# A change to a kernel

A Trainium2 kernel in raw Bass. Each change is traced through the code before it is run; then its result is given, and at the end why.

## The inputs

From the reference program:

~~~python
kernel_name = 'mk_perceiver_d2_seqx_r2_e4c3b0'
~~~

The reference program's inputs, by name, type and shape:

~~~text
x: float32 [1, 512, 512]
ctx_1024: float32 [1, 8192, 512]
mask_BxS2_bk0: bool [1, 8192]
mask_Bx1xSxS2_ik1: int32 [1, 1, 512, 8192]
L0_xattn_Wq: float32 [512, 512]
L0_xattn_bq: float32 [512]
L0_xattn_Wkv: float32 [1024, 512]
L0_xattn_bkv: float32 [1024]
L0_xattn_qn_w: float32 [32]
L0_xattn_qn_b: float32 [32]
L0_xattn_kn_w: float32 [32]
L0_xattn_kn_b: float32 [32]
L0_xattn_Wo: float32 [512, 512]
L0_xattn_bo: float32 [512]
L0_attn_w_qkv: float32 [512, 1536]
L0_attn_b_qkv: float32 [1536]
L0_attn_w_out: float32 [512, 512]
L0_attn_b_out: float32 [512]
L0_ffn_router: float32 [512, 8]
L0_ffn_W1: float32 [8, 512, 2048]
L0_ffn_W2: float32 [8, 2048, 512]
L1_xattn_Wq: float32 [512, 512]
L1_xattn_bq: float32 [512]
L1_xattn_Wk: float32 [512, 512]
L1_xattn_bk: float32 [512]
L1_xattn_Wv: float32 [512, 512]
L1_xattn_bv: float32 [512]
L1_xattn_Wo: float32 [512, 512]
L1_xattn_bo: float32 [512]
L1_attn_cantor_coords: float32 [1024]
L1_attn_Wq: float32 [512, 512]
L1_attn_Wk: float32 [512, 512]
L1_attn_Wv: float32 [512, 512]
L1_attn_Wo: float32 [512, 512]
L1_attn_bo: float32 [512]
L1_ffn_Wg: float32 [512, 8]
L1_ffn_W1: float32 [8, 512, 1024]
L1_ffn_W2: float32 [8, 1024, 512]
~~~

## The kernel

This version passes the check below. Parts that the changes do not touch are left out, as marked.

~~~python
from contextlib import ExitStack
import numpy as np
import concourse.bass as bass
from concourse import mybir
F32 = mybir.dt.float32
BF16 = mybir.dt.bfloat16
I32 = mybir.dt.int32
U8 = mybir.dt.uint8
ALU = mybir.AluOpType
ACT = mybir.ActivationFunctionType
AX = mybir.AxisListType
P = 128
D = 512
T = 512
NQ = T // P
DC = D // P
H = 16
HD = D // H
G = P // HD
S2 = 8192
KB = 512
NB = S2 // KB
KT_ = KB // P
E = 8
NR = 15
# ... lines 26 to 33 left out
C_N0, C_L0, C_N1, C_L1, C_NR, C_E, C_M = 0, 1, 32, 33, 64, 65, 81
def consts():
    p = np.arange(P)
# ... lines 37 to 42 stand in the diff
         "index": np.tile(p[:, None], (1, P)) * 1.0,
         "head_cols": (p[:, None] // HD == p[None, :] % G) / HD,
         "head_rows": (p[:, None] % HD == p[None, :] // HD) * 1.0,
         "pick": np.tile(pick[:, None], (1, P)), "rows": rows}
    return np.concatenate([c[k] for k in CONST], axis=1).astype(np.float32)
# ... lines 48 to 63 left out
    for _ in range(3):
        parts.append(a.astype(bf))
        a = a - parts[-1].astype(np.float32)
    return np.stack(parts, axis=-3)
class Attention:
    def __init__(self, name, wq, wk, wv, wo, bo, fixed=None, count=None, norm=False, row_mask=False):
        self.name, self.wq, self.wk, self.wv, self.wo, self.bo = name, wq, wk, wv, wo, bo
        self.fixed = fixed
# ... lines 72 to 89 left out
def wait_alone(eng, sem, value):
    eng.wait_ge(sem, value)
    eng.sem_inc(UNWAITED[0], 1)
def raised(nc, m, loops):
    fresh, m.fresh = m.fresh, []
    if not loops:
        return 0
    for j, sem in enumerate(fresh):
        (nc.gpsimd, nc.sync, nc.vector)[j % 3].sem_inc(sem, 1)
    nc.all_engine_barrier()
    return 1
# ... lines 101 to 118 left out
def active_blocks(nc, m, tag, flags, count, unmasked=None):
    steps_done, products_done, loaded = m.sem(tag + "_dve"), m.sem(tag + "_pe"), m.sem(tag + "_loaded")
    F, POS, LST, RF = m.small[0:NB, 80:81], m.small[0:NB, 82:83], m.small[0:NB, 84:84 + NB], m.small[:, 116:120]
    with nc.Block() as block:
        @block.sync
        def _(sp):
            if unmasked is None:
                sp.dma_start(m.CON[:, :, :], m.d["consts"].rearrange("p (k n) -> p k n", n=P)).then_inc(loaded, 16)
                sp.dma_start(m.KMW[0:NB, :], m.d["keymask"]).then_inc(loaded, 16)
                sp.wait_ge(loaded, 32)
                for t, src in ((m.VT[:, :, :], m.d["vectors"].rearrange("p (v c) -> p v c", c=4)),
                               (m.X[:, :, :], m.d["x"].rearrange("(t p) d -> p t d", p=P))):
                    sp.dma_start(t, src).then_inc(loaded, 16)
                sp.wait_ge(loaded, 64)
        @block.vector
        def _(dve):
# ... lines 135 to 168 left out
        def _(pe):
            t = nc.tensor
            k = 7
            if unmasked is not None:
# ... lines 173 to 176 left out
                for q in range(NQ):
                    t.matmul(m.bank[0][0:NB, 1 + q:2 + q], m.ones[:, 0:NB], RF[:, q:q + 1], start=False, stop=True,
                             skip_group_check=True)
# ... lines 180 to 190 left out
def normalise(nc, m, tag, L=None):
    steps_done, std_ready, transposed, copied = m.sem(tag + "_ln"), m.sem(tag + "_ln_sqrt"), m.sem(tag + "_ln_tr"), m.sem(tag + "_ln_xnt")
# ... lines 193 to 195 left out
    with nc.Block() as block:
        @block.sync
        def _(sp):
            if L is not None:
                for t, src, sem in ((m.WQ, L.wq, m.wq_loaded), (m.WK, L.wk, m.wkv_loaded), (m.WV, L.wv, m.wkv_loaded)):
                    sp.dma_start(t[:, :, :], m.d[src].rearrange("(c p) n -> p c n", p=P)).then_inc(sem, 16)
        @block.vector
        def _(dve):
            v = nc.vector
            for t in range(NQ):
                v.bn_stats(ST[:, 6 * t:6 * t + 6], m.X[:, t, :]).then_inc(steps_done, 1)
            dve.wait_ge(steps_done, 4)
            for t in range(NQ):
                v.bn_aggr(MV[:, 2 * t:2 * t + 2], ST[:, 6 * t:6 * t + 6]).then_inc(steps_done, 1)
            dve.wait_ge(steps_done, 8)
            v.tensor_scalar(SD, MV.rearrange("p (t k) -> p t k", k=2)[:, :, 1], 1e-5, None, ALU.add).then_inc(steps_done, 1)
            dve.wait_ge(std_ready, 1)
            v.reciprocal(SD, SD).then_inc(steps_done, 1)
            dve.wait_ge(steps_done, 10)
            for t in range(NQ):
                v.tensor_scalar(m.XN[:, t, :], m.X[:, t, :], MV[:, 2 * t:2 * t + 1], SD[:, t:t + 1],
                                ALU.subtract, ALU.mult).then_inc(steps_done, 1)
            for c in (0, 2):
                dve.wait_ge(transposed, c + 1)
                v.tensor_copy(m.XNT[:, c, :], m.bank[c][:, :]).then_inc(copied, 1)
        @block.scalar
        def _(act):
            act.wait_ge(steps_done, 9)
            nc.scalar.activation(SD, SD, ACT.Sqrt).then_inc(std_ready, 1)
            for c in (1, 3):
                act.wait_ge(transposed, c + 1)
                nc.scalar.activation(m.XNT[:, c, :], m.bank[c][:, :], ACT.Copy).then_inc(copied, 1)
            act.wait_ge(copied, DC)
        @block.tensor
        def _(pe):
            pe.wait_ge(steps_done, 14)
            for c in range(DC):
                for t in range(NQ):
                    last = nc.tensor.transpose(m.bank[c][:, t * P:(t + 1) * P], m.XN[:, t, c * P:(c + 1) * P], m.ident[:, :])
                last.then_inc(transposed, 1)
# ... lines 236 to 245 left out
def rows(g, n=HD):
    return slice(HD * g, HD * g + n)
def queries(nc, m, L):
    n = L.name
    steps_done, projected = m.sem(n + "_q_dve"), m.sem(n + "_q_pe")
# ... lines 251 to 331 left out
def row_maxima(nc, m, L):
    Q = queries(nc, m, L)
    m.fresh = []
# ... lines 335 to 363 left out
    B = raised(nc, m, dyn)
# ... lines 365 to 370 left out
    def load_context(eng, j, kbs):
        at = slice(L.count + 1 + j, L.count + 2 + j) if isinstance(j, int) else bass.ds(j + (L.count + 1), 1)
        b = eng.value_load(m.CTL[0:1, at], min_val=0, max_val=NB - 1)
        for kb in kbs:
            eng.dma_start(m.CT[:, :, kb * P:(kb + 1) * P],
                          m.d["ctx"][bass.ds(b, 1), :, :, kb * P:(kb + 1) * P].rearrange("a p c k -> (a p) c k")).then_inc(context_loaded[kb], 16)
    with nc.Block() as block:
        @block.sync
        def _(sp):
            nb = blocks_to_do(sp, m, L)
            def load_mask(j):
                b = sp.value_load(m.CTL[0:1, (bass.ds(j + (L.count + 1), 1) if not isinstance(j, int) else slice(j + L.count + 1, j + L.count + 2))],
                                  min_val=0, max_val=NB - 1)
                if L.row_mask:
                    sp.dma_start(m.MI[:, :, :], m.d["mask_q"][bass.ds(b, 1)].rearrange("a p t k -> (a p) t k")).then_inc(mask_loaded, 16)
                else:
                    sp.dma_start(m.KMW[:, :], m.d["keymask"][bass.ds(b, 1)].to_broadcast([P, KB // 4])).then_inc(mask_loaded, 16)
            def keep_keys(j, c):
                wait_alone(sp, keys_final, j * DC + c + 1 + B)
                sp.dma_start(m.KSAVE[one(j), :, c, :].rearrange("a p n -> (a p) n"), m.KF[:, c, :]).then_inc(keys_stored[c], 16)
            def keep_values(j, kb):
                wait_alone(sp, bank_read, j * NPROD + V_PROD + kb + 1 + B)
                sp.dma_start(m.VSAVE[one(j), :, kb, :].rearrange("a p n -> (a p) n"), m.V[:, kb, :]).then_inc(values_stored[kb], 16)
            if dyn:
                load_context(sp, 0, range(KT_))
                load_mask(0)
            else:
# ... lines 398 to 403 stand in the diff
                    keep_values(j, kb)
                for c in range(DC):
                    keep_keys(j, c)
            keep(0)
            def load_counted(i):
                with sp.If(i < NB // 4):
                    i4 = first_iterations(nc, i)
                    wait_alone(sp, counted, i * 4 * NQ + B)
                    for u in range(4):
                        sp.dma_start(m.COUNT[u], m.d["mask_q"][bass.ds(i4 * 4 + u, 1)].rearrange("a p t k -> (a p) t k")).then_inc(count_loaded[u], 16)
# ... lines 414 to 428 left out
        def _(pe):
# ... lines 430 to 525 left out
        def _(act):
# ... lines 527 to 689 left out
def shifts(nc, m, L):
    n = L.name
    steps_done, transposed, cleared, shifts_written = (m.sem(n + x) for x in ("_shift_dve", "_shift_tr", "_shift_zero", "_shift_copied"))
    m.wo_loaded = m.sem(n + "_wo")
    R, PART = m.small[:, 0:64], m.MXB
# ... lines 695 to 748 left out
    inverted, normalised, output_ready, x_added, chunk_ready = (m.sem(n + x) for x in ("_inv", "_norm", "_proj", "_x", "_biased"))
# ... lines 750 to 790 left out
def weighted_values(nc, m, L):
    M, O = shifts(nc, m, L), project_out(nc, m, L)
    m.fresh = []
    n = L.name + "_pv"
    mask_loaded, scores_ready, exp_ready, product_done, sum_taken = (m.sem(n + x) for x in ("_mask", "_scores", "_exp", "_product", "_psum"))
    added_up, bias_ready, sum_zeroed = (m.sem(n + x) for x in ("_acc", "_bias", "_zeroed"))
    keys_loaded = [m.sem(f"{n}_keys{c}") for c in range(DC)]
    steps = [(c, k) for c in range(DC) for k in range(KT_)]
# ... lines 799 to 803 left out
    B = raised(nc, m, dyn)
    with nc.Block() as block:
        @block.sync
        def _(sp):
            nb = blocks_to_do(sp, m, L)
            def load_mask(j):
                b = sp.value_load(m.CTL[0:1, (bass.ds(j + (L.count + 1), 1) if not isinstance(j, int) else slice(j + L.count + 1, j + L.count + 2))],
                                  min_val=0, max_val=NB - 1)
# ... lines 812 to 837 left out
        def _(pe):
            nb = blocks_to_do(pe, m, L)
            t = nc.tensor
            def times_values(i, s):
# ... lines 842 to 846 left out
                for g in range(G):
                    h = G * c + g
                    last = t.matmul(m.bank[6 + c % 2][rows(g), q0:q1], m.V[:, kt[k], HD * h:HD * h + HD],
                                    m.PE_[:, s % NP, g, q0:q1], start=k == 0, stop=k == KT_ - 1,
                                    skip_group_check=not dyn)
# ... lines 852 to 917 left out
        def _(pool):
            M.gpsimd(pool)
            O.gpsimd(pool)
        @block.scalar
        def _(act):
            nb = blocks_to_do(act, m, L)
            a = nc.scalar
            def exponentials(i, s):
                c, k = steps[s]
                q0, q1 = L.queries_of[kt[k]]
                act.wait_ge(product_done, i * NS + max(0, s - NP + 1) + B)
                act.wait_ge(sum_taken, i * NS + max(0, s - NP + 1) + B)
                for half in range(2):
                    act.wait_ge(scores_ready, (i * NS + s) * 2 + half + 1 + B)
                    a.activation(m.PE_[:, s % NP, 2 * half:2 * half + 2, q0:q1], m.pair[(2 * s + half) % 3][:, :, q0:q1],
                                 ACT.Exp).then_inc(exp_ready, 1)
            def body(i):
                for s in range(NS):
                    exponentials(i, s)
            M.scalar(act)
            over_blocks(act, L, nb, body)
            O.scalar(act)
        @block.vector
        def _(dve):
            nb = blocks_to_do(dve, m, L)
            v = nc.vector
            def bias(i, kb):
                dve.wait_ge(mask_loaded, i * 16 + 16 + B)
                if L.row_mask:
                    v.scalar_tensor_tensor(m.MBK[:, kb, :], m.MI[:, kb, :], 1.0, m.RNROW[:, :],
                                           ALU.is_equal, ALU.mult).then_inc(bias_ready, 1)
                else:
                    ks = slice(kb * P, (kb + 1) * P)
                    v.tensor_scalar(m.KEYROW[:, ks], m.KM[:, ks], m.rows[:, 0:1], m.rows[:, 1:2],
                                    ALU.mult, ALU.add).then_inc(bias_ready, 1)
            def body(i):
                def add_up(c):
                    dve.wait_ge(product_done, i * NS + KT_ * c + KT_ + B)
                    if dyn:
                        dve.wait_ge(added_up, i * DC + c + B)
                        v.tensor_tensor(m.OACC[:, c, :], m.OACC[:, c, :], m.bank[6 + c % 2], ALU.add).then_inc(added_up, 1)
                    else:
                        v.tensor_copy(m.OACC[:, c, :], m.bank[6 + c % 2]).then_inc(added_up, 1)
                for s, (c, k) in enumerate(steps):
# ... lines 962 to 965 left out
                    dve.wait_ge(exp_ready, (i * NS + s) * 2 + 2 + B)
# ... lines 967 to 970 left out
                    else:
                        v.tensor_tensor(dst, dst, m.PE_[:, s % NP, :, q0:q1], ALU.add).then_inc(sum_taken, 1)
# ... lines 973 to 982 left out
            over_blocks(dve, L, nb, body)
            O.vector(dve)
def attention(nc, m, L):
# ... lines 986 to 994 stand in the diff
    T1, T2 = s[:, 96:128], s[:, 128:160]
    MM = [s[:, 160:164], s[:, 164:168]]
    IX, AA, BB = s[:, 168:172], s[:, 172:176], s[:, 176:180]
    SM = s[:, 180:212]
    NE, RD, CU = s[0:E, 212:213], s[0:E, 213:214], s[0:E, 214:215]
    LE = s[0:E, 216:232]
    RK = s[:, 232:264]
    def r3(x):
        return x.rearrange("p (t e) -> p t e", e=E)
# ... lines 1004 to 1023 stand in the diff
            m.steps = 0
            def do(ins):
                m.steps += 1
                ins.then_inc(steps_done, 1)
                dve.wait_ge(steps_done, m.steps)
            dve.wait_ge(products_done, 1)
            do(v.tensor_copy(LG, m.bank[0][:, 0:32]))
            if probs:
# ... lines 1032 to 1034 left out
                dve.wait_ge(exp_ready, 1)
# ... lines 1036 to 1039 left out
            for k in range(2):
# ... lines 1041 to 1044 left out
                do(v.tensor_reduce(IX, r3(T2), AX.X, ALU.min))
                do(v.tensor_tensor(r3(ONE[k]), ramp8, bc(IX), ALU.is_equal))
                if k == 0:
# ... lines 1048 to 1054 stand in the diff
                do(v.reciprocal(BB, AA))
# ... lines 1056 to 1088 stand in the diff
            pe.wait_ge(router_loaded, 16)
            for q in range(NQ):
                for d in range(DC):
                    last = t.matmul(m.bank[0][:, E * q:E * q + E], m.XNT[:, d, q * P:(q + 1) * P], m.WR[:, d, :],
                                    start=d == 0, stop=d == DC - 1)
# ... lines 1094 to 1104 stand in the diff
            t.matmul(m.bank[4][:, 0:E], RD.to_broadcast([E, P]), m.before[0:E, 0:E], start=True, stop=True)
# ... lines 1106 to 1245 stand in the diff
                    for k in range(NF):
# ... lines 1247 to 1277 stand in the diff
        m.d = d
        m.mark = {}
        def sb(name, shape, dt=F32):
            return ctx.enter_context(nc.sbuf_tensor(name, shape, dt))
        m.open_sems, m.fresh = [], []
        def sem(name):
            m.open_sems.append(nc.alloc_semaphore(name=name))
            m.fresh.append(m.open_sems[-1])
            return m.open_sems[-1]
# ... lines 1287 to 1290 left out
        m.sem = sem
        m.X, m.XN, m.XNT = sb("X", [P, NQ, D]), sb("XN", [P, NQ, D]), sb("XNT", [P, DC, T])
        m.BIG = sb("BIG", [P, 8 * DC * KB])
        m.KF, m.CT, m.V = sb("KF", [P, DC, KB]), sb("CT", [P, DC, KB]), sb("V", [P, KT_, D])
# ... lines 1295 to 1302 stand in the diff
        m.COUNT = [big(2 + k).bitcast(I32).rearrange("p (q n) -> p q n", q=NQ) for k in range(4)]
        rest = 6 * DC * KB
        m.JUNK = m.BIG[:, rest:rest + 2 * KB].bitcast(BF16).rearrange("p (b n) -> p b n", n=KB)
# ... lines 1306 to 1312 left out
        m.MI, m.MB = m.MASK[:, 0].bitcast(I32), m.MASK[:, 1]
# ... lines 1314 to 1319 left out
        m.CON, m.VT = sb("CON", [P, len(CONST), P]), sb("VT", [P, len(VEC), 4])
        m.IDB, m.ONEB, m.PICK = (sb(x, [P, P], BF16) for x in ("IDB", "ONEB", "PICK"))
        m.KMW, m.KBIAS = sb("KM", [P, KB // 4], I32), sb("KBIAS", [P, KT_])
# ... lines 1323 to 1341 stand in the diff
        attention(nc, m, Attention("L0x", "L0x_wq", "L0x_wk", "L0x_wv", "L0x_wo", 0, count=C_N0, norm=True))
        layer_done()
# ... lines 1344 to 1351 stand in the diff
        layer_done()
# ... lines 1353 to 1360 stand in the diff
            def _(sp):
                sp.dma_start(out.rearrange("(t p) d -> p t d", p=P), m.X[:, :, :]).then_inc(stored, 16)
                sp.wait_ge(stored, 16)
        layer_done()
def laid_out(i):
# ... lines 1366 to 1375 left out
    d["L0x_wq"], d["L0x_wk"], d["L0x_wv"], d["L0x_wo"] = a["L0_xattn_Wq"].T, wkv[:D].T, wkv[D:].T, a["L0_xattn_Wo"].T
    w = a["L0_attn_w_qkv"]
    d["L0a_wq"], d["L0a_wk"], d["L0a_wv"], d["L0a_wo"] = w[:, :D], w[:, D:2 * D], w[:, 2 * D:], a["L0_attn_w_out"]
# ... lines 1379 to 1386 stand in the diff
           "zero": np.zeros(D, np.float32)}
    for x in ("qn_w", "qn_b", "kn_w", "kn_b"):
        vec[x] = np.tile(a[f"L0_xattn_{x}"], D // HD)
# ... lines 1390 to 1406 left out
~~~

## The check

Each version is built for the chip and then run in the instruction-level simulator with its race detector on. The run must end, and the outputs must be finite and agree with the reference within bounds. A version can fail by a data race, a semaphore race, a deadlock, NaN or inf, wrong values, a read of memory that it has not written, or a refusal by the build. The simulator fills memory that was never written with NaN and refuses most reads of bytes that still belong to an earlier tile.

## Change 1, to the kernel above

~~~diff
--- before.py
+++ after.py
@@ -37,6 +37,7 @@
     pick = (p % HD == 3) * 1.0
     rows = np.zeros((P, P))
     rows[:, 0], rows[:, 1] = -NEG * pick, np.where(pick > 0, NEG, 1.0)
+    rows[:, HD:2 * HD] = p[:, None] % HD == p[None, :HD]
     c = {"ident": np.eye(P), "group_mean": (p[:, None] // HD == p[None, :] // HD) / HD,
          "before": (p[:, None] < p[None, :]) * 1.0, "upto": (p[:, None] <= p[None, :]) * 1.0,
          "ones": np.ones((P, P)), "ramp": np.tile(p[None, :], (P, 1)) * 1.0,
@@ -398,6 +399,11 @@
                 sp.dma_start(m.MB[:, :, :], m.d["biases"][L.fixed, 0]).then_inc(mask_loaded, 16)
                 for j in range(BIAS_PARTS[L.fixed]):
                     sp.dma_start(m.MBF[j], m.d["bias_parts"][L.fixed, :, j]).then_inc(m.bias_loaded, 16)
+                if L.fixed == 0:
+                    slots_cleared = m.sem(n + "_slots")
+                    for table in (m.XS, m.YS):
+                        sp.dma_start(table[:, :], m.d["zeros"].to_broadcast(list(table.shape))).then_inc(slots_cleared, 16)
+                    sp.wait_ge(slots_cleared, 32)
                 return
             def keep(j):
                 for kb in range(KT_):
@@ -986,9 +992,19 @@
     normalise(nc, m, L.name, L)
     row_maxima(nc, m, L)
     weighted_values(nc, m, L)
-def route(nc, m, tag, router, probs):
-    parts_ready, rest_ready = m.sem(tag + "_parts12"), m.sem(tag + "_rests")
-    router_loaded, steps_done, products_done, exp_ready = m.sem(tag + "_router"), m.sem(tag + "_rt_dve"), m.sem(tag + "_rt_pe"), m.sem(tag + "_rt_act")
+def mixture(nc, m, tag, router, w1, w2, F, RS, probs, relu2):
+    NF = F // KB
+    XTRA = RS - P
+    steps_done, products_done, exp_ready, router_loaded = (m.sem(tag + x) for x in ("_rt_dve", "_rt_pe", "_rt_act", "_router"))
+    scattered, gathered = m.sem(tag + "_scattered"), [m.sem(f"{tag}_gathered{j}") for j in range(2 * NQ)]
+    m.fresh = []
+    w1_loaded, w2_loaded, hidden_ready, w2_used = ([m.sem(f"{tag}_{x}_{k}") for k in range(NF)] for x in ("w1", "w2", "h", "used"))
+    rows_loaded, transposed, tokens_copied = (m.sem(tag + x) for x in ("_rows", "_tr", "_tokens"))
+    activated, hidden_copied, extra_ready, extra_copied = (m.sem(tag + x) for x in ("_sigmoid", "_act", "_extra", "_extra_in"))
+    extra_summed, output_copied, extra_output_copied = (m.sem(tag + x) for x in ("_folded", "_yout", "_yextra"))
+    output_stored, extra_stored = m.sem(tag + "_ystored"), m.sem(tag + "_xstored")
+    B = raised(nc, m, True)
+    x_added = m.sem(tag + "_xadd")
     s = m.small
     LG = s[:, 0:32]
     ONE = [s[:, 32:64], s[:, 64:96]]
@@ -1004,20 +1020,22 @@
     def bc(x):
         return x.unsqueeze(2).to_broadcast([P, NQ, E])
     ramp8 = m.ramp[:, 0:E].unsqueeze(1).to_broadcast([P, NQ, E])
-    def second_part(act):
-        act.wait_ge(rest_ready, 1)
-        nc.scalar.activation(m.XP[1], m.PS[:, :, :], ACT.Copy).then_inc(parts_ready, 1)
+    GW = m.GW[:, :].rearrange("p (t k) -> p t k", k=2)
+    GS = m.GS[:, :].rearrange("p (t k) -> p t k", k=2)
+    slot = [m.BIG[:, k * DC * KB:(k + 1) * DC * KB].rearrange("p (c n) -> p c n", c=DC) for k in range(8)]
+    W1, W2 = slot[0:NF], slot[NF:2 * NF]
+    ROWS, ROWSX = m.CT[:, 0, :], m.CT[0:XTRA, 1, :]
+    XE = m.KF[:, :, :].rearrange("p c n -> p (c n)")[:, 0:DC * RS].rearrange("p (c n) -> p c n", n=RS)
+    EX = m.V[:, :, :].rearrange("p c n -> p (c n)")[:, 0:8 * RS].rearrange("p (a b n) -> p a b n", a=2, b=2)
+    HS = m.PB[:, :, :, :].rearrange("p a b n -> p (a b n)")[:, 0:4 * NF * RS].rearrange("p (a n) -> p a n", n=RS)
+    Y, YX4, YX = m.PS[:, 0, :], m.PS[:, 1, :], m.PS[0:XTRA, 2, :]
+    GY = m.ACC[:, :, :, :].rearrange("p a c n -> p (a c) n")
+    hidden = [m.pair[j][:, :, 0:2 * RS] for j in range(2)]
+    tokens = m.pair[2][:, :, 0:2 * RS]
+    YB, YXB = m.bank[6], m.bank[7]
+    slots = (NR + 1) * RS
+    XS, YS = (t[0:slots, :].rearrange("(r s) d -> r s d", s=RS) for t in (m.XS, m.YS))
     with nc.Block() as block:
-        @block.sync
-        def _(sp):
-            sp.dma_start(m.WR[:, :, :], m.d[router].rearrange("(c p) e -> p c e", p=P)).then_inc(router_loaded, 16)
-        @block.gpsimd
-        def _(pool):
-            R = m.PS[:, :, :]
-            pool.wait_ge(parts_ready, 1)
-            nc.gpsimd.tensor_tensor(R, m.XN[:, :, :], m.XP[0], ALU.subtract).then_inc(rest_ready, 1)
-            pool.wait_ge(parts_ready, 2)
-            nc.gpsimd.tensor_tensor(m.XP[2], R, m.XP[1], ALU.subtract).then_inc(rest_ready, 1)
         @block.vector
         def _(dve):
             v = nc.vector
@@ -1048,7 +1066,36 @@
                     do(v.scalar_tensor_tensor(T1, ONE[0], LOWEST, LG, ALU.mult, ALU.add))
             do(v.tensor_tensor(SM, ONE[0], ONE[1], ALU.add))
             m.mark["selected"] = m.steps
-            GW = m.GW[:, :].rearrange("p (t k) -> p t k", k=2)
+            if not probs:
+                do(v.tensor_tensor(AA, MM[1], MM[0], ALU.subtract))
+                m.mark["exp"] = m.steps
+            dve.wait_ge(products_done, 2)
+            do(v.tensor_copy(NE, m.bank[2][0:E, 0:1]))
+            do(v.tensor_scalar(RD, NE, float(RS), None, ALU.is_gt))
+            for k in range(2, -(-T // RS)):
+                do(v.scalar_tensor_tensor(RD, NE, float(RS * k), RD, ALU.is_gt, ALU.add))
+            m.mark["rounds"] = m.steps
+            do(v.tensor_copy(RK, m.bank[1][:, 0:32]))
+            do(v.tensor_scalar(T2, RK, float(RS), None, ALU.is_ge))
+            do(v.scalar_tensor_tensor(r3(RK), ramp8, float(RS), r3(RK), ALU.mult, ALU.add))
+            dve.wait_ge(products_done, 3)
+            do(v.tensor_scalar(CU, m.bank[3][0:E, 0:1], float(E), None, ALU.add))
+            do(v.tensor_scalar(LE, m.ramp[0:E, 0:16], CU, None, ALU.is_ge))
+            m.mark["of_round"] = m.steps
+            do(v.tensor_scalar(T1[:, 0:E], m.bank[4][:, 0:E], float(RS), float(RS * (E - 1)), ALU.mult, ALU.add))
+            do(v.scalar_tensor_tensor(T1[:, 0:E], m.ramp[:, 0:E], -float(RS), T1[:, 0:E], ALU.mult, ALU.add))
+            do(v.tensor_tensor(r3(T2), r3(T2), T1[:, 0:E].unsqueeze(1).to_broadcast([P, NQ, E]), ALU.mult))
+            do(v.tensor_tensor(RK, RK, T2, ALU.add))
+            for k in range(2):
+                do(v.tensor_tensor(T2, RK, ONE[k], ALU.mult))
+                do(v.tensor_reduce(GS[:, :, k], r3(T2), AX.X, ALU.add))
+            do(v.tensor_copy(m.GSI[:, :], m.GS[:, :]))
+            m.mark["slots"] = m.steps
+            do(v.tensor_scalar(m.CTL[0:1, C_NR:C_NR + 1], m.bank[5][0:1, 0:1], float(E), None, ALU.add))
+            do(v.tensor_copy(m.CTL[0:1, C_E:C_E + E], m.ramp[0:1, 0:E]))
+            dve.wait_ge(products_done, 4)
+            do(v.tensor_copy(m.CTL[0:1, C_E + E:C_E + 16], m.bank[6][0:1, E:16]))
+            m.mark["listed"] = m.steps
             if probs:
                 do(v.tensor_tensor(AA, MM[0], MM[1], ALU.add))
                 do(v.tensor_scalar(AA, AA, 1e-8, None, ALU.add))
@@ -1056,33 +1103,119 @@
                 do(v.tensor_tensor(GW[:, :, 0], MM[0], BB, ALU.mult))
                 do(v.tensor_tensor(GW[:, :, 1], MM[1], BB, ALU.mult))
             else:
-                do(v.tensor_tensor(AA, MM[1], MM[0], ALU.subtract))
-                m.mark["exp"] = m.steps
                 dve.wait_ge(exp_ready, 1)
                 do(v.tensor_scalar(BB, AA, 1.0, None, ALU.add))
                 do(v.reciprocal(BB, BB))
                 do(v.tensor_copy(GW[:, :, 0], BB))
                 do(v.tensor_tensor(GW[:, :, 1], AA, BB, ALU.mult))
-            dve.wait_ge(products_done, 2)
-            do(v.tensor_copy(NE, m.bank[2][0:E, 0:1]))
-            do(v.tensor_scalar(RD, NE, 0.0, None, ALU.is_gt))
-            for k in range(1, NQ):
-                do(v.scalar_tensor_tensor(RD, NE, float(P * k), RD, ALU.is_gt, ALU.add))
-            m.mark["rounds"] = m.steps
-            do(v.tensor_copy(RK, m.bank[1][:, 0:32]))
-            dve.wait_ge(products_done, 3)
-            do(v.tensor_copy(CU, m.bank[3][0:E, 0:1]))
-            do(v.tensor_scalar(LE, m.ramp[0:E, 0:16], CU, None, ALU.is_ge))
-            m.mark["of_round"] = m.steps
-            do(v.tensor_scalar(T1[:, 0:E], m.bank[4][:, 0:E], float(P), None, ALU.mult))
-            do(v.tensor_tensor(r3(RK), r3(RK), T1[:, 0:E].unsqueeze(1).to_broadcast([P, NQ, E]), ALU.add))
-            GS = m.GS[:, :].rearrange("p (t k) -> p t k", k=2)
-            for k in range(2):
-                do(v.tensor_tensor(T2, RK, ONE[k], ALU.mult))
-                do(v.tensor_reduce(GS[:, :, k], r3(T2), AX.X, ALU.add))
-            do(v.tensor_copy(m.CTL[0:1, C_NR:C_NR + 1], m.bank[5][0:1, 0:1]))
-            dve.wait_ge(products_done, 4)
-            do(v.tensor_copy(m.CTL[0:1, C_E:C_E + 16], m.bank[6][0:1, 0:16]))
+            nr = dve.value_load(m.CTL[0:1, C_NR:C_NR + 1], min_val=0, max_val=NR)
+            dve.wait_ge(transposed, 1 + B)
+            v.tensor_copy(XE[:, :, :].rearrange("p (a c) n -> p a (c n)", a=2), tokens).then_inc(tokens_copied, 1)
+            with dve.Fori(0, NR) as i:
+                with dve.If(i < nr):
+                    for k in range(NF):
+                        out = HS[:, 4 * k:4 * k + 4, :].rearrange("p (a b) n -> p a (b n)", a=2)
+                        ex = EX[:, k % 2]
+                        if relu2:
+                            dve.wait_ge(hidden_ready[k], i + 1 + B)
+                            v.tensor_scalar(ex, hidden[k % 2], 0.0, None, ALU.max).then_inc(activated, 1)
+                            dve.wait_ge(activated, i * NF + k + 1 + B)
+                            v.tensor_tensor(out, ex, ex, ALU.mult).then_inc(hidden_copied, 1)
+                        else:
+                            dve.wait_ge(activated, i * NF + k + 1 + B)
+                            v.tensor_tensor(out, ex, hidden[k % 2], ALU.mult).then_inc(hidden_copied, 1)
+                    dve.wait_ge(transposed, i + 2 + B)
+                    v.tensor_copy(XE[:, :, :].rearrange("p (a c) n -> p a (c n)", a=2), tokens).then_inc(tokens_copied, 1)
+                    if XTRA:
+                        dve.wait_ge(extra_ready, i + 1 + B)
+                        v.tensor_copy(YX4, YXB).then_inc(extra_copied, 1)
+                        dve.wait_ge(extra_stored, i * 16 + B)
+                        dve.wait_ge(extra_summed, i + 1 + B)
+                        v.tensor_copy(YX, YXB[0:XTRA, :]).then_inc(extra_output_copied, 1)
+            for q in range(NQ):
+                for k in range(2):
+                    j = 2 * q + k
+                    dve.wait_ge(gathered[j], 16)
+                    if k:
+                        dve.wait_ge(x_added, j)
+                    v.scalar_tensor_tensor(m.X[:, q, :], GY[:, j, :], m.GW[:, j:j + 1], m.X[:, q, :],
+                                           ALU.mult, ALU.add).then_inc(x_added, 1)
+            dve.wait_ge(x_added, 2 * NQ)
+        @block.sync
+        def _(sp):
+            sp.dma_start(m.WR[:, :, :], m.d[router].rearrange("(c p) e -> p c e", p=P)).then_inc(router_loaded, 16)
+            def load_w1(e, k):
+                sp.dma_start(W1[k], m.d[w1][e, k].rearrange("a p c n -> (a p) c n")).then_inc(w1_loaded[k], 16)
+            def load_w2(e, k):
+                sp.dma_start(W2[k], m.d[w2][e, k].rearrange("a p c n -> (a p) c n")).then_inc(w2_loaded[k], 16)
+            def load_rows(r):
+                sp.dma_start(ROWS, XS[r, 0:P, :].rearrange("a s d -> (a s) d")).then_inc(rows_loaded, 16)
+                if XTRA:
+                    sp.dma_start(ROWSX, XS[r, P:RS, :].rearrange("a s d -> (a s) d")).then_inc(rows_loaded, 16)
+            for k in range(NF):
+                load_w1(slice(0, 1), k)
+            for k in range(NF):
+                load_w2(slice(0, 1), k)
+            sp.wait_ge(scattered, 2 * NQ * 16)
+            load_rows(slice(0, 1))
+            sp.wait_ge(steps_done, m.mark["listed"])
+            nr = sp.value_load(m.CTL[0:1, C_NR:C_NR + 1], min_val=0, max_val=NR)
+            with sp.Fori(0, NR) as i:
+                with sp.If(i < nr):
+                    wait_alone(sp, transposed, i + 1 + B)
+                    load_rows(bass.ds(i + 1, 1))
+                    with sp.If(i + 1 < nr):
+                        e = bass.ds(sp.value_load(m.CTL[0:1, bass.ds(i + (C_E + 1), 1)], min_val=0, max_val=E - 1), 1)
+                        for k in range(NF):
+                            wait_alone(sp, hidden_ready[k], i + 1 + B)
+                            load_w1(e, k)
+                        for k in range(NF):
+                            wait_alone(sp, w2_used[k], i + 1 + B)
+                            load_w2(e, k)
+            wait_alone(sp, rows_loaded, nr * (32 if XTRA else 16) + (32 if XTRA else 16) + B)
+        @block.gpsimd
+        def _(pool):
+            pool.wait_ge(steps_done, m.mark["slots"])
+            for q in range(NQ):
+                for k in range(2):
+                    j = 2 * q + k
+                    nc.gpsimd.indirect_dma_start(m.XS[:, :], bass.IndirectOffsetOnAxis(ap=m.GSI[:, j:j + 1], axis=0),
+                                                 m.XN[:, q, :], None).then_inc(scattered, 16)
+            pool.wait_ge(steps_done, m.mark["listed"])
+            nr = pool.value_load(m.CTL[0:1, C_NR:C_NR + 1], min_val=0, max_val=NR)
+            if XTRA:
+                wait_alone(pool, extra_stored, nr * 16 + B)
+            wait_alone(pool, output_stored, nr * 16 + B)
+            for q in range(NQ):
+                for k in range(2):
+                    j = 2 * q + k
+                    nc.gpsimd.indirect_dma_start(GY[:, j, :], None, m.YS[:, :],
+                                                 bass.IndirectOffsetOnAxis(ap=m.GSI[:, j:j + 1], axis=0)).then_inc(gathered[j], 16)
+            pool.wait_ge(gathered[2 * NQ - 1], 16)
+        @block.scalar
+        def _(act):
+            act.wait_ge(steps_done, m.mark["exp"])
+            if probs:
+                nc.scalar.activation(LG, LG, ACT.Exp).then_inc(exp_ready, 1)
+            else:
+                nc.scalar.activation(AA, AA, ACT.Exp).then_inc(exp_ready, 1)
+            act.wait_ge(steps_done, m.mark["listed"])
+            nr = act.value_load(m.CTL[0:1, C_NR:C_NR + 1], min_val=0, max_val=NR)
+            with act.Fori(0, NR) as i:
+                with act.If(i < nr):
+                    if not relu2:
+                        for k in range(NF):
+                            act.wait_ge(hidden_ready[k], i + 1 + B)
+                            act.wait_ge(hidden_copied, i * NF + max(0, k - 1) + B)
+                            nc.scalar.activation(EX[:, k % 2], hidden[k % 2], ACT.Sigmoid).then_inc(activated, 1)
+                    act.wait_ge(output_stored, i * 16 + B)
+                    act.wait_ge(w2_used[NF - 1], i + 1 + B)
+                    nc.scalar.activation(Y, YB, ACT.Copy).then_inc(output_copied, 1)
+                    wait_alone(act, output_copied, i + 1 + B)
+                    act.dma_start(YS[bass.ds(i, 1), 0:P, :].rearrange("a s d -> (a s) d"), Y).then_inc(output_stored, 16)
+                    if XTRA:
+                        wait_alone(act, extra_output_copied, i + 1 + B)
+                        act.dma_start(YS[bass.ds(i, 1), P:RS, :].rearrange("a s d -> (a s) d"), YX).then_inc(extra_stored, 16)
         @block.tensor
         def _(pe):
             t = nc.tensor
@@ -1094,11 +1227,11 @@
             last.then_inc(products_done, 1)
             pe.wait_ge(steps_done, m.mark["selected"])
             for q in range(NQ):
+                last = t.matmul(m.bank[2][0:E, 0:1], r3(SM)[:, q, :], m.ones[:, 0:1], start=q == 0, stop=q == NQ - 1)
+            for q in range(NQ):
                 for b in range(q + 1):
-                    t.matmul(m.bank[1][:, E * q:E * q + E], (m.before if b == q else m.ones)[:, :], r3(SM)[:, b, :],
-                             start=b == 0, stop=b == q)
-            for q in range(NQ):
-                last = t.matmul(m.bank[2][0:E, 0:1], r3(SM)[:, q, :], m.ones[:, 0:1], start=q == 0, stop=q == NQ - 1)
+                    last = t.matmul(m.bank[1][:, E * q:E * q + E], (m.before if b == q else m.ones)[:, :], r3(SM)[:, b, :],
+                                    start=b == 0, stop=b == q)
             last.then_inc(products_done, 1)
             pe.wait_ge(steps_done, m.mark["rounds"])
             t.matmul(m.bank[3][0:E, 0:1], m.upto[0:E, 0:E], RD, start=True, stop=True)
@@ -1106,140 +1239,17 @@
             t.matmul(m.bank[5][0:1, 0:1], RD, m.ones[0:E, 0:1], start=True, stop=True).then_inc(products_done, 1)
             pe.wait_ge(steps_done, m.mark["of_round"])
             t.matmul(m.bank[6][0:1, 0:16], m.ones[0:E, 0:1], LE, start=True, stop=True).then_inc(products_done, 1)
-        @block.scalar
-        def _(act):
-            nc.scalar.activation(m.XP[0], m.XN[:, :, :], ACT.Copy).then_inc(parts_ready, 1)
-            if not probs:
-                second_part(act)
-            act.wait_ge(steps_done, m.mark["exp"])
-            if probs:
-                nc.scalar.activation(LG, LG, ACT.Exp).then_inc(exp_ready, 1)
-                second_part(act)
-            else:
-                nc.scalar.activation(AA, AA, ACT.Exp).then_inc(exp_ready, 1)
-def experts(nc, m, tag, w1, w2, F, relu2):
-    m.fresh = []
-    NF = F // KB
-    w1_loaded, w2_loaded = ([m.sem(f"{tag}_{w}_{k}") for k in range(NF)] for w in ("w1", "w2"))
-    token_hots_ready, weight_hots_ready, gather_ready, tokens_copied = (m.sem(tag + x) for x in ("_token_of_slot", "_weight_of_slot", "_gather", "_gathered"))
-    hidden_ready, hidden_copied, output_copied, scatter_ready = (m.sem(tag + x) for x in ("_h", "_act", "_yout", "_scatter"))
-    x_added, transposed, transposes_copied, output_ready, activated, slots_moved = (m.sem(tag + x) for x in ("_xadd", "_tr", "_trout", "_used", "_exp", "_dve"))
-    slot = [m.BIG[:, k * DC * KB:(k + 1) * DC * KB].rearrange("p (c n) -> p c n", c=DC) for k in range(8)]
-    W1, W2 = slot[0:4], slot[4:8]
-    DG, DW, XE = m.KF, m.V, m.CT[:, 0, :]
-    DGB = m.KF[:, :, 3 * P:4 * P].bitcast(BF16)[:, :, 0:P]
-    HT = m.PB[:, :, :, :].rearrange("p a b (c n) -> p (a b c) n", n=P)
-    HS = HT[:, 0:4 * NF, :]
-    EX = m.MI[:, :, :].bitcast(F32)
-    HR = m.MB
-    row = [m.CT[:, c, :].bitcast(BF16) for c in (1, 3)]
-    DT, WS, Y, YP = row[0][:, 0:T], m.small[:, 0:1], m.CT[:, 2, :], [row[1][:, 0:D], row[1][:, D:2 * D], row[0][:, T:T + D]]
-    weight_ready, parts_ready, rest_ready = m.sem(tag + "_weight"), m.sem(tag + "_yparts"), m.sem(tag + "_yrest")
-    B = raised(nc, m, True)
-    with nc.Block() as block:
-        @block.sync
-        def _(sp):
-            nr = sp.value_load(m.CTL[0:1, C_NR:C_NR + 1], min_val=0, max_val=NR)
-            with sp.Fori(0, NR) as i:
-                with sp.If(i < nr):
-                    e = sp.value_load(m.CTL[0:1, bass.ds(i + C_E, 1)], min_val=0, max_val=E - 1)
-                    for k in range(NF):
-                        wait_alone(sp, hidden_ready, i * NF + B)
-                        sp.dma_start(W1[k], m.d[w1][bass.ds(e, 1), :, k * KB:(k + 1) * KB].rearrange("a (c p) n -> p (a c) n", p=P)).then_inc(w1_loaded[k], 16)
-                    for k in range(NF):
-                        wait_alone(sp, output_ready, i * NF + B)
-                        sp.dma_start(W2[k], m.d[w2][bass.ds(e, 1), k * KB:(k + 1) * KB, :].rearrange("a (c p) n -> p (a c) n", p=P)).then_inc(w2_loaded[k], 16)
-        @block.vector
-        def _(dve):
-            v = nc.vector
-            nr = dve.value_load(m.CTL[0:1, C_NR:C_NR + 1], min_val=0, max_val=NR)
-            def token_hots(i):
-                for q in range(NQ):
-                    for k in range(2):
-                        j = 2 * q + k
-                        last = v.tensor_scalar(DG[:, q, P * k:P * k + P], m.ramp[:, :], m.GS[:, j:j + 1], None, ALU.is_equal)
-                last.then_inc(token_hots_ready, 1)
-                dve.wait_ge(token_hots_ready, i * 2 + 1 + B)
-                v.tensor_tensor(DGB, DG[:, :, 0:P], DG[:, :, P:2 * P], ALU.add).then_inc(token_hots_ready, 1)
-            def weight_hots(i):
-                for q in range(NQ):
-                    for k in range(2):
-                        j = 2 * q + k
-                        last = v.tensor_scalar(DW[:, q, P * k:P * k + P], m.ramp[:, :], m.GS[:, j:j + 1], m.GW[:, j:j + 1],
-                                               ALU.is_equal, ALU.mult)
-                last.then_inc(weight_hots_ready, 1)
-                dve.wait_ge(weight_hots_ready, i * 2 + 1 + B)
-                v.tensor_tensor(DW[:, :, 2 * P:3 * P], DW[:, :, 0:P], DW[:, :, P:2 * P], ALU.add).then_inc(weight_hots_ready, 1)
-                v.tensor_scalar(m.GS[:, :], m.GS[:, :], float(P), None, ALU.subtract).then_inc(slots_moved, 1)
-            token_hots(0)
-            weight_hots(0)
-            dve.wait_ge(gather_ready, 1 + B)
-            v.tensor_copy(XE, m.bank[1][:, :]).then_inc(tokens_copied, 1)
-            with dve.Fori(0, NR) as i:
-                with dve.If(i < nr):
-                    dve.wait_ge(gather_ready, i + 1 + B)
-                    dve.wait_ge(slots_moved, i + 1 + B)
-                    dve.wait_ge(token_hots_ready, i * 2 + 2 + B)
-                    token_hots(i + 1)
-                    for k in range(NF):
-                        hb = m.bank[2 + k % 2][:, :]
-                        out = HS[:, 4 * k:4 * k + 4, :].rearrange("p a n -> p (a n)")
-                        if relu2:
-                            dve.wait_ge(hidden_ready, i * NF + k + 1 + B)
-                            v.tensor_scalar(HR[:, k, :], hb, 0.0, None, ALU.max).then_inc(activated, 1)
-                            dve.wait_ge(activated, i * NF + k + 1 + B)
-                            v.tensor_tensor(out, HR[:, k, :], HR[:, k, :], ALU.mult).then_inc(hidden_copied, 1)
-                        else:
-                            dve.wait_ge(activated, i * NF + k + 1 + B)
-                            v.tensor_tensor(out, EX[:, k, :], hb, ALU.mult).then_inc(hidden_copied, 1)
-                    dve.wait_ge(transposed, i + 1 + B)
-                    dve.wait_ge(scatter_ready, i * NQ + B)
-                    v.tensor_reduce(WS, m.bank[1][:, :], AX.X, ALU.add).then_inc(weight_ready, 1)
-                    v.tensor_scalar(DT, m.bank[1][:, :], 0.0, None, ALU.is_gt).then_inc(transposes_copied, 1)
-                    dve.wait_ge(weight_hots_ready, i * 2 + 2 + B)
-                    weight_hots(i + 1)
-                    dve.wait_ge(output_ready, (i + 1) * NF + B)
-                    dve.wait_ge(weight_ready, i + 1 + B)
-                    v.tensor_scalar(YP[0], m.bank[0][:, :], WS, None, ALU.mult).then_inc(parts_ready, 1)
-                    v.tensor_scalar(Y, m.bank[0][:, :], WS, None, ALU.mult).then_inc(output_copied, 1)
-                    dve.wait_ge(output_copied, i + 1 + B)
-                    dve.wait_ge(parts_ready, i * 3 + 1 + B)
-                    v.tensor_tensor(Y, Y, YP[0], ALU.subtract).then_inc(rest_ready, 1)
-                    dve.wait_ge(rest_ready, i + 1 + B)
-                    v.tensor_copy(YP[1], Y).then_inc(parts_ready, 1)
-                    dve.wait_ge(parts_ready, i * 3 + 2 + B)
-                    v.tensor_tensor(YP[2], Y, YP[1], ALU.subtract).then_inc(parts_ready, 1)
-                    dve.wait_ge(gather_ready, i + 2 + B)
-                    dve.wait_ge(hidden_ready, i * NF + NF + B)
-                    v.tensor_copy(XE, m.bank[1][:, :]).then_inc(tokens_copied, 1)
-                    dve.wait_ge(x_added, i * NQ + B)
-                    for q in range(NQ):
-                        dve.wait_ge(scatter_ready, i * NQ + q + 1 + B)
-                        v.tensor_tensor(m.X[:, q, :], m.X[:, q, :], m.bank[4 + q][:, :], ALU.add).then_inc(x_added, 1)
-            wait_alone(dve, x_added, nr * NQ + B)
-        @block.scalar
-        def _(act):
-            if relu2:
-                return
-            nr = act.value_load(m.CTL[0:1, C_NR:C_NR + 1], min_val=0, max_val=NR)
-            with act.Fori(0, NR) as i:
-                with act.If(i < nr):
-                    for k in range(NF):
-                        act.wait_ge(hidden_ready, i * NF + k + 1 + B)
-                        nc.scalar.activation(EX[:, k, :], m.bank[2 + k % 2][:, :], ACT.Sigmoid).then_inc(activated, 1)
-        @block.tensor
-        def _(pe):
-            t = nc.tensor
+            def transposes(i):
+                pe.wait_ge(rows_loaded, i * (32 if XTRA else 16) + (32 if XTRA else 16) + B)
+                for d in range(DC):
+                    out = tokens[:, d // 2, (d % 2) * RS:(d % 2) * RS + RS]
+                    last = t.transpose(out[:, 0:P], ROWS[:, d * P:(d + 1) * P], m.ident[:, :])
+                    if XTRA:
+                        last = t.transpose(out[:, P:RS], ROWSX[:, d * P:(d + 1) * P], m.ident[0:XTRA, 0:XTRA])
+                last.then_inc(transposed, 1)
+            pe.wait_ge(steps_done, m.mark["listed"])
             nr = pe.value_load(m.CTL[0:1, C_NR:C_NR + 1], min_val=0, max_val=NR)
-            def gather(i):
-                pe.wait_ge(token_hots_ready, i * 2 + 2 + B)
-                for d in range(DC):
-                    for j in range(3):
-                        for q in range(NQ):
-                            last = t.matmul(m.bank[1][:, d * P:(d + 1) * P], m.XP[j][:, q, d * P:(d + 1) * P],
-                                            DGB[:, q, :], start=j + q == 0, stop=j == 2 and q == NQ - 1)
-                last.then_inc(gather_ready, 1)
-            gather(0)
+            transposes(0)
             with pe.Fori(0, NR) as i:
                 with pe.If(i < nr):
                     pe.wait_ge(tokens_copied, i + 1 + B)
@@ -1247,31 +1257,30 @@
                         pe.wait_ge(w1_loaded[k], i * 16 + 16 + B)
                         pe.wait_ge(hidden_copied, i * NF + max(0, k - 1) + B)
                         for f in range(4):
+                            out = hidden[k % 2][:, f // 2, (f % 2) * RS:(f % 2) * RS + RS]
                             for d in range(DC):
-                                last = t.matmul(m.bank[2 + k % 2][:, f * P:(f + 1) * P], W1[k][:, d, f * P:(f + 1) * P],
-                                                XE[:, d * P:(d + 1) * P], start=d == 0, stop=d == DC - 1)
-                        last.then_inc(hidden_ready, 1)
-                    pe.wait_ge(weight_hots_ready, i * 2 + 2 + B)
-                    for q in range(NQ):
-                        last = t.transpose(m.bank[1][:, q * P:(q + 1) * P], DW[:, q, 2 * P:3 * P], m.ident[:, :])
-                    last.then_inc(transposed, 1)
+                                last = t.matmul(out, W1[k][:, d, f * P:(f + 1) * P], XE[:, d, :], start=d == 0, stop=d == DC - 1)
+                        last.then_inc(hidden_ready[k], 1)
+                    transposes(i + 1)
                     pe.wait_ge(output_copied, i + B)
+                    if XTRA:
+                        pe.wait_ge(extra_output_copied, i + B)
                     for k in range(NF):
                         pe.wait_ge(w2_loaded[k], i * 16 + 16 + B)
                         pe.wait_ge(hidden_copied, i * NF + k + 1 + B)
+                        if XTRA:
+                            for f in range(4):
+                                last = t.matmul(YXB[rows(f), :], HS[:, 4 * k + f, P:RS], W2[k][:, f, :],
+                                                start=k == 0, stop=k == NF - 1, skip_group_check=True)
+                            if k == NF - 1:
+                                last.then_inc(extra_ready, 1)
                         for f in range(4):
-                            last = t.matmul(m.bank[0][:, :], HS[:, 4 * k + f, :], W2[k][:, f, :],
-                                            start=k + f == 0, stop=(k == NF - 1 and f == 3))
-                        last.then_inc(output_ready, 1)
-                    pe.wait_ge(transposes_copied, i + 1 + B)
-                    gather(i + 1)
-                    pe.wait_ge(x_added, i * NQ + B)
-                    for j in range(3):
-                        pe.wait_ge(parts_ready, i * 3 + j + 1 + B)
-                        for q in range(NQ):
-                            last = t.matmul(m.bank[4 + q][:, :], DT[:, q * P:(q + 1) * P], YP[j], start=j == 0, stop=j == 2)
-                            if j == 2:
-                                last.then_inc(scatter_ready, 1)
+                            last = t.matmul(YB, HS[:, 4 * k + f, 0:P], W2[k][:, f, :],
+                                            start=k + f == 0, stop=(k == NF - 1 and f == 3), skip_group_check=True)
+                        last.then_inc(w2_used[k], 1)
+                    if XTRA:
+                        pe.wait_ge(extra_copied, i + 1 + B)
+                        t.matmul(YXB[0:XTRA, :], m.fold[:, 0:XTRA], YX4, start=True, stop=True).then_inc(extra_summed, 1)
 def build(nc, d, out):
     with ExitStack() as ctx:
         m = Chip()
@@ -1295,8 +1304,6 @@
         m.PB, m.PS = sb("PB", [P, 2, G, T]), sb("PS", [P, G, T])
         m.ACC = sb("ACC", [P, 2, DC, T])
         m.OACC, m.DACC = m.ACC[:, 0], m.ACC[:, 1]
-        m.XP = [m.ACC[:, :, :, :].bitcast(BF16).rearrange("p a c n -> p (a c n)")[:, 0:3 * DC * KB].rearrange(
-            "p (j c n) -> p j c n", j=3, c=DC)[:, j] for j in range(3)]
         def big(k, n=1):
             return m.BIG[:, k * DC * KB:(k + n) * DC * KB]
         m.KW, m.SQ = (big(k).rearrange("p (c n) -> p c n", c=DC) for k in (0, 1))
@@ -1323,19 +1330,21 @@
         m.KM = m.KMW[:, :].bitcast(U8)
         m.MX, m.MXB, m.MXW = sb("MX", [P, H * NQ]), sb("MXB", [P, H * NQ], BF16), sb("MXW", [P, H * NQ])
         m.RA, m.RN, m.WR = sb("RA", [P, NQ]), sb("RN", [P, NQ]), sb("WR", [P, DC, E])
-        m.GS, m.GW = sb("GS", [P, 2 * NQ]), sb("GW", [P, 2 * NQ])
+        m.GS, m.GW, m.GSI = sb("GS", [P, 2 * NQ]), sb("GW", [P, 2 * NQ]), sb("GSI", [P, 2 * NQ], I32)
         m.UNMASKED = m.SUMS = sb("UNMASKED", [P, NQ, NB])
         m.EPS, m.MINUS1 = sb("EPS", [P, 1]), sb("MINUS1", [P, 1])
         m.small, m.CTL = sb("small", [P, 264]), sb("CTL", [1, C_M + NB + 1], I32)
         tiles = {k: m.CON[:, i, :] for i, k in enumerate(CONST)}
         m.ident, m.gmean, m.before, m.upto, m.ones, m.ramp, m.index, m.head_cols, m.head_rows, m.pick, m.rows = (
             tiles[k] for k in CONST)
+        m.fold = m.rows[:, HD:2 * HD]
         m.vec = lambda name: m.VT[:, VEC.index(name), :]
         banks = ctx.enter_context(nc.psum_tensor("banks", [P, 8, 512], F32))
         m.bank = [banks[:, i, :] for i in range(8)]
         m.pair = [banks[:, 2 * i:2 * i + 2, :] for i in range(3)]
         m.KSAVE = nc.dram_tensor("k_saved", (NB + 1, P, DC, KB), F32, kind="Internal").ap()
         m.VSAVE = nc.dram_tensor("v_saved", (NB + 1, P, KT_, D), F32, kind="Internal").ap()
+        m.XS, m.YS = (nc.dram_tensor(x, ((NR + 1) * (P + HD), D), F32, kind="Internal").ap() for x in ("x_slots", "y_slots"))
         UNWAITED[:] = [nc.alloc_semaphore(name="unwaited")]
         active_blocks(nc, m, "blocks0", None, C_N0)
         layer_done()
@@ -1344,8 +1353,7 @@
         attention(nc, m, Attention("L0a", "L0a_wq", "L0a_wk", "L0a_wv", "L0a_wo", 1, fixed=0))
         layer_done()
         normalise(nc, m, "L0f")
-        route(nc, m, "L0f", "L0f_router", False)
-        experts(nc, m, "L0f", "L0f_w1", "L0f_w2", 2048, False)
+        mixture(nc, m, "L0f", "L0f_router", "L0f_w1", "L0f_w2", 2048, P + HD, False, False)
         layer_done()
         active_blocks(nc, m, "blocks1", None, C_N1, m.UNMASKED[:, :, :])
         attention(nc, m, Attention("L1x", "L1x_wq", "L1x_wk", "L1x_wv", "L1x_wo", 2, count=C_N1, row_mask=True))
@@ -1353,8 +1361,7 @@
         attention(nc, m, Attention("L1a", "L1a_wq", "L1a_wk", "L1a_wv", "L1a_wo", 3, fixed=1))
         layer_done()
         normalise(nc, m, "L1f")
-        route(nc, m, "L1f", "L1f_router", True)
-        experts(nc, m, "L1f", "L1f_w1", "L1f_w2", 1024, True)
+        mixture(nc, m, "L1f", "L1f_router", "L1f_w1", "L1f_w2", 1024, P, True, True)
         stored = m.sem("stored")
         with nc.Block() as block:
             @block.sync
@@ -1379,8 +1386,11 @@
     for s, l in (("L1x", "L1_xattn"), ("L1a", "L1_attn")):
         for x in "qkvo":
             d[f"{s}_w{x}"] = a[f"{l}_W{x}"].T
-    d["L0f_router"], d["L0f_w1"], d["L0f_w2"] = a["L0_ffn_router"], a["L0_ffn_W1"], a["L0_ffn_W2"]
-    d["L1f_router"], d["L1f_w1"], d["L1f_w2"] = a["L1_ffn_Wg"], a["L1_ffn_W1"], a["L1_ffn_W2"]
+    d["L0f_router"], d["L1f_router"] = a["L0_ffn_router"], a["L1_ffn_Wg"]
+    for s, l in (("L0f", "L0_ffn"), ("L1f", "L1_ffn")):
+        d[f"{s}_w1"] = a[f"{l}_W1"].reshape(E, DC, P, -1, KB).transpose(0, 3, 2, 1, 4)
+        d[f"{s}_w2"] = a[f"{l}_W2"].reshape(E, -1, 4, P, D).transpose(0, 1, 3, 2, 4)
+    d["zeros"] = np.zeros((1, D), np.float32)
     b0, ba = a["L0_xattn_bkv"], a["L0_attn_b_qkv"]
     vec = {"L0x_bq": a["L0_xattn_bq"], "L0x_bk": b0[:D], "L0x_bv": b0[D:], "L0a_bq": ba[:D], "L0a_bk": ba[D:2 * D],
            "L0a_bv": ba[2 * D:], "L1x_bq": a["L1_xattn_bq"], "L1x_bk": a["L1_xattn_bk"], "L1x_bv": a["L1_xattn_bv"],
~~~

### Trace

1. Hunks in order:
   - `consts` fills `rows[:, 32:64]` with `p % 32 == n`.
   - The fixed==0 attention layer clears `m.XS` and `m.YS` in DRAM on sync, with `slots_cleared`.
   - `route` and `experts` merge into `mixture`. It adds new semaphores, views on BIG, CT, KF, V, PB, PS and ACC, and `hidden` (banks 0-3), `tokens` (4-5), `YB` (6), `YXB` (7).
   - The slot arithmetic is rewritten. Tokens are scattered to XS and results gathered from YS by indirect DMA.
   - The PE counts change order, and the PE loop is new.
   - `m.XP` goes. `m.GSI`, `m.fold`, `m.XS` and `m.YS` come.
   - Callers pass RS=160 with NF=4, and RS=128 with NF=2. Weights are laid out again.

2. Slot arithmetic. For RS=160, `range(2, 4)` gives thresholds 160, 320, 480; for RS=128 it gives 128, 256, 384. A first-round token gets `rank + 160*e`. An overflowing one adds `RS*before + RS*7 - RS*e`, so it lands at `RS*(8+before) + rank - RS`. For e=2, rank 170, before=1 that is 1450 = 9*160+10, correct. `T2` is taken before `RK` is overwritten. Do the rounds exceed NR? With 1024 pairs, extra rounds are at most 7 at RS=128, so nr ≤ 15, and round 15 is still a legal row block of 16.

3. Round list. Entries 0..7 are the ramp. Entries 8..15 count experts with `CU <= r`, where CU is the cumulative count plus 8. Round 0 is always expert 0, which matches the `slice(0, 1)` preload. CTL columns 65..80 stop short of C_M=81.

4. Router PSUM. `products_done` 2 now follows the bank 1 products, with bank 2 before them, and DVE reads both after it. Value 3 follows banks 3, 4, 5 and value 4 follows bank 6. PE starts `transposes(0)` into banks 4-5 only after `listed`, which comes after DVE's last PSUM read. For `not probs`, AA is written before the `exp` mark and untouched until `exp_ready`.

5. Who writes XS before `load_rows`? Unused slots are read too. `m.d["zeros"].to_broadcast` fills both tables and sync waits for 32. Then 8 scatters raise `scattered` to 128 = `2 * NQ * 16`, and sync waits for that full count. In the second mixture stale rows are finite and their outputs are never gathered. Indices within one scatter are distinct, as are those of different scatters, since each (token, k) has its own rank within its expert and each expert has its own row blocks.

6. Scatter inputs: `pool.wait_ge(steps_done, m.mark["slots"])` covers GSI, an I32 copy of GS, and XN is complete from `normalise`. Both are legal for the Pool queue.

7. Base values. `scattered`, `gathered` and the router semaphores are made before `m.fresh = []`, and their waits have no B. Loop semaphores are made after it and carry B=1. `x_added` is made after `raised` and its waits are j and 8, without B. These agree.

8. Rows, XTRA=32. i=0: `transposes(0)` waits 32+1. Sync then waits `transposed` 1+B and loads round 1. PE in round 0 waits 64+1. At i=14 the last load is row 15, and the final wait is nr*32+32+1. Is CT overwritten under PE? The load follows `transposed` i+1, so no. Two DMAs share `rows_loaded`, but only the full sum is waited for.

9. W1, W2. Sync reloads `W1[k]` after `hidden_ready[k]` i+1 and `W2[k]` after `w2_used[k]` i+1. Both sit on the last PE reader; the Trainium skill on TensorE says matmuls finish in program order. Could sync starve PE? From sync's round i, PE in round i needs only row block i+1, issued before the weight waits of that round; its weights were issued in sync's round i-1 or the preload. No cycle.

10. Hidden banks. k=0 waits `hidden_copied` i*NF; k=2 waits i*NF+1, so k=0's pair is drained; k=3 waits i*NF+2. ACT's EX[k%2] uses the same bound. DVE's copy follows `activated`, so ACT has also left the banks. ACT may read pair 1 while DVE reads pair 0; these are different banks. Extents are 2*160=320 fp32, below 512. Groups f=0 and f=1 share a bank but run one after another, so the clearing of the bits costs nothing.

11. XE and tokens. PE waits `tokens_copied` i+1 before overwriting banks 4-5. DVE rewrites XE after `transposed` i+2, which follows round i's W1 products. HS of round i+1 is written only after hidden products issued behind round i's W2 products. No stale read here.

12. Extra rows. Four products go to `YXB[rows(f), :]`, one quadrant each, started at k==0; the PSUM page makes groups in different quadrants independent. `extra_ready` leads to `YX4`, `extra_copied`, the fold into partitions 0..31, `extra_summed`, `YX`, `extra_output_copied`. PE next enters bank 7 after `extra_output_copied` i+B. `m.fold[:, 0:32]` sums p%32, right. YX waits for `extra_stored` i*16+B. Does DVE's bank 7 read collide with PE? PE is in bank 6, and ACT reads bank 6 only after `w2_used[NF-1]`.

13. Output. ACT waits `output_stored` i*16+B before rewriting Y, and `wait_alone` on `output_copied` before the store. Pool waits both stored totals before gathering. DVE waits each `gathered[j]`, and the second add to `X[:, q]` waits `x_added` j=2q+1, exactly the adds so far.

14. View sizes: XE 640 of 2048, EX 1280 of 2048, HS 2560 of 4096, GY 8x512 = ACC. W1 `reshape(E, DC, P, -1, KB).transpose(0, 3, 2, 1, 4)` gives [E,NF,P,DC,KB], as read; W2 gives [E,NF,P,4,D]. SBUF grows by 32 bytes.

15. At RS=128, `m.CT[0:0, 1, :]` and `m.PS[0:0, 2, :]` are formed without a guard, though every use is under `if XTRA`. Whether empty slices are refused cannot be read from the lines. In the relu2 path `ex` is rewritten only after hidden products that waited for `hidden_copied` i*NF, so all earlier reads are done.

16. Weighing: no certain fault emerged. The riskiest new access is the scatter into XS followed by plain reads, closed by `sp.wait_ge(scattered, 2 * NQ * 16)`. Remaining doubt is the empty slices, and how the detector takes eight unordered scatters into one DRAM tensor. The forecast is a pass.

Verdict before the run: it passes the check (chance of passing: 77 in 100).

### Result

The version passed the check. It also gave the right result on a Trainium2 chip.

## Why change 1 passed

A near version failed with a data race:

~~~text
RaceCondition: Single-core race (core 0)
READ(CTL) without proper synchronization with prior op WRITE(CTL) which is DVE instruction #569, but this READ is only synchronized with DVE instructions through #568.
Prior Instruction I-4870 : DVE TensorScalarPtr wait:S[L0f_rt_dve]>=35 out=[dt.int32@CTL_set+64:[[98, 1], [1, 1]]] in=[dt.float32@banks_set+2560:[[4096, 1], [1, 1]], 8] op0=AluOpType.add reverse0=False op1=AluOpType.bypass reverse1=False apply_transpose=False is_tensor_scalar_addr=False is_scalar_tensor_tensor=False is_tensor_tensor_scan=False negate_second_output=False  update:S[L0f_rt_dve]++1
[cut]
~~~

From that version to this one:

~~~diff
--- before.py
+++ after.py
@@ -402,6 +402,7 @@
                 if L.fixed == 0:
                     slots_cleared = m.sem(n + "_slots")
-                    sp.dma_start(m.XS[:, :], m.d["zeros"].to_broadcast(list(m.XS.shape))).then_inc(slots_cleared, 16)
-                    sp.wait_ge(slots_cleared, 16)
+                    for table in (m.XS, m.YS):
+                        sp.dma_start(table[:, :], m.d["zeros"].to_broadcast(list(table.shape))).then_inc(slots_cleared, 16)
+                    sp.wait_ge(slots_cleared, 32)
                 return
             def keep(j):
@@ -1158,4 +1159,5 @@
             sp.wait_ge(scattered, 2 * NQ * 16)
             load_rows(slice(0, 1))
+            sp.wait_ge(steps_done, m.mark["listed"])
             nr = sp.value_load(m.CTL[0:1, C_NR:C_NR + 1], min_val=0, max_val=NR)
             with sp.Fori(0, NR) as i:
~~~

The weak place is the round count. DVE writes `m.CTL[0:1, C_NR:C_NR + 1]` after the `slots` mark, and sync reads it with `value_load`. Sync's earlier `sp.wait_ge(scattered, 2 * NQ * 16)` reaches DVE only through Pool, whose scatters waited for `m.mark["slots"]`. That mark is set at the copy into `m.GSI`, one DVE step before the count is written.

The near version lacked `sp.wait_ge(steps_done, m.mark["listed"])`. Its message fits exactly: the unprotected write is to `CTL_set+64`, which is C_NR, from `banks_set+2560`, bank 5 (5 × 512). It is DVE #569, while the read was ordered only through #568, likely the `m.GSI` copy. The message does not name the reading engine; the differing line makes sync's read the likely one.

With the wait, `listed` covers the count, the ramp entries and the entries from bank 6, so sync's later expert loads are covered too. Pool, ACT and PE each wait for `listed` before their own `value_load`; DVE waits on every `do` step. The rule, from the message, is that a wait covers only writes up to the step it reaches. The other differing edit, zeroing `m.YS`, does not touch CTL.

The trace in hindsight. The forecast was right. No step checked sync's read of CTL, though: step 3 checked what CTL holds, and step 4 used `listed` only for PE and banks 4-5. Step 16 named the scatter into XS, closed by `sp.wait_ge(scattered, 2 * NQ * 16)`, as the riskiest access. That wait is sound for XS (8 × 16 = 128), but the near version had it and still raced on CTL. So the pass was reached without closing the place where the near version broke. Steps 15 and 16 left two doubts open: the empty slices at XTRA=0, and eight mutually unordered scatters into one DRAM tensor. The pass settles both for this build and checker.

To carry over. When a kernel moves a runtime count or list into a merged block, check for each engine that reads it with `value_load` that its own wait reaches the step that writes it; a wait through a DMA chain started at an earlier mark does not.
